# A change to a kernel

A Trainium2 kernel in raw Bass. Each change is traced through the code before it is run; then its result is given, and at the end why.

## The inputs

From the reference program:

~~~python
kernel_name = 'mk_cond_resid_d2_seqx_r2_4a87ed'
_drawn_inputs = setup_inputs
def setup_inputs(seed: int=0):
    np.random.seed(seed)
    _w = jnp.asarray
    def _rec_inputs():
        import jax
        import jax.numpy as jnp
        _rk = jax.random.key(seed)
        x = -0.000125 + 0.9999 * jax.random.normal(jax.random.fold_in(_rk, 1), (4, 1024, 512), jnp.float32)
        _lenS = 1024 - jax.random.randint(jax.random.fold_in(_rk, 7), (4,), 0, max(1, 1024 // 4) + 1, jnp.int32)
        _lenS2 = 1024 - jax.random.randint(jax.random.fold_in(_rk, 8), (4,), 0, max(1, 1024 // 4) + 1, jnp.int32)
        cond_1024 = 0.00513981 + 1.0024 * jax.random.normal(jax.random.fold_in(_rk, 11), (4, 512), jnp.float32)
        return (x, cond_1024)
    x, cond_1024 = _rec_inputs()
    def _L0_cond_setup():
        import jax, jax.numpy as jnp
        import numpy as np
        IN_FEATURES = 512
        OUT_FEATURES = 512
        BATCH = 32
        SEQ = 512
        EPS = 1e-08
        key = jax.random.key(seed)
        k1, k2, k3 = jax.random.split(key, 3)
        Efou = jax.random.normal(k1, (BATCH, SEQ, IN_FEATURES), dtype=jnp.float32)
        y = jax.random.normal(k2, (BATCH, IN_FEATURES), dtype=jnp.float32)
        weight = jax.random.normal(k3, (IN_FEATURES, OUT_FEATURES), dtype=jnp.float32)
        return {'Efou': Efou, 'y': y, 'weight': weight}
    _L0_cond_all = _L0_cond_setup()
    _L0_cond_in = {k: v for k, v in _L0_cond_all.items() if k in ('weight',)}
    del _L0_cond_all
    def _L1_cond_setup():
        import jax, jax.numpy as jnp
        import numpy as np
        D, HS, HE, E, K = (512, 1024, 512, 8, 2)
        B, T = (4, 512)
        N_SHARED = 1
        key = jax.random.key(seed)
        ks = jax.random.split(key, 9)
        g = lambda k, shape, s: jax.random.normal(k, shape, jnp.float32) * s
        return {'x': g(ks[0], (B, T, D), 1.0), 't_emb': g(ks[1], (B, D), 1.0), 'router_W': g(ks[2], (2 * D, E), 0.01), 'router_bias': jnp.zeros((E,), jnp.float32), 'w1': g(ks[3], (D, HS), 0.02), 'w3': g(ks[4], (D, HS), 0.02), 'w2': g(ks[5], (HS, D), 0.02), 'W1e': g(ks[6], (E, D, HE), 0.02), 'W2e': g(ks[7], (E, HE, D), 0.02)}
    _L1_cond_all = _L1_cond_setup()
    _L1_cond_in = {k: v for k, v in _L1_cond_all.items() if k in ('router_W', 'router_bias', 'w1', 'w3', 'w2', 'W1e', 'W2e')}
    del _L1_cond_all
    return {'x': x, 'cond_1024': cond_1024, 'L0_cond_weight': _L0_cond_in['weight'], 'L1_cond_router_W': _L1_cond_in['router_W'], 'L1_cond_router_bias': _L1_cond_in['router_bias'], 'L1_cond_w1': _L1_cond_in['w1'], 'L1_cond_w3': _L1_cond_in['w3'], 'L1_cond_w2': _L1_cond_in['w2'], 'L1_cond_W1e': _L1_cond_in['W1e'], 'L1_cond_W2e': _L1_cond_in['W2e']}
def setup_inputs(seed=0):
    import zlib
    import numpy as np
    out = dict(_drawn_inputs(seed))
    spreads = {'L1_cond_router_bias': (0.0, 0.769)}
    factors = {'L1_cond_router_W': 19.985}
    for name, (base, spread) in spreads.items():
        noise = np.random.default_rng([zlib.crc32(name.encode()), seed]).standard_normal(out[name].shape)
        drawn = base * np.exp(spread * noise) if base else spread * noise
        out[name] = jnp.asarray(drawn.astype(out[name].dtype))
    for name, factor in factors.items():
        out[name] = (out[name] * factor).astype(out[name].dtype)
    return out
~~~

## The kernel

This version passes the check below. Parts that the changes do not touch are left out, as marked.

~~~python
import numpy as np
import concourse.bass as bass
from concourse import mybir
from concourse.alu_op_type import AluOpType as ALU
from contextlib import ExitStack
FP32 = mybir.dt.float32
FP32R = mybir.dt.float32r
INT32 = mybir.dt.int32
ACT = mybir.ActivationFunctionType
AX = mybir.AxisListType
P = 128
BATCH, SEQ, D = 4, 1024, 512
TOK = BATCH * SEQ
DC = D // P
HS = 1024
HC = HS // P
HE = 512
E = 8
K = 2
BLK = 512
NBLK = TOK // BLK
SUB = BLK // P
NT = TOK // P
RING = 4
TILES = K * TOK // P + E - 1
PAIR = 2
PADDED = -(-TILES // PAIR) * PAIR
SLOTS = PADDED * P
TURN_LAG = 2
LAG = TURN_LAG + 1
PADROWS = P
Q = 32
PADS = (SLOTS - K * TOK) // P
ROW = D + 2
XB = 4
EPS = 1e-8
THIRD = 1.0 / 3.0
PIECE = 1024
HALF = DC * D
EP = E * 2 * HALF // PIECE
WRING = 4
HRING = 2 * WRING
KIB = 1024
C_ID, C_TRI, C_ONE, C_THR, C_REV, C_TIX, C_END = 0, 128, 256, 384, 416, 424, 424 + TILES
def piece_at(n, hc):
    if isinstance(n, int) and n < 2:
        half, m = HC // 2 * n, hc
    elif hc % 2 == 0:
        half, m = HC // 4 * (n + 2), hc // 2
    else:
        return None
    return half * 2 + m, half + m // 2, half + (m + 1) // 2, m % 2
def shared_moe_kernel(nc, xT, w0, condT, router_w, router_b, shared_w, expert_w, consts, tokid, padslots, padrows, out):
    ctx = ExitStack()
    with ctx:
        base = -(-nc.sbuf_base // 128) * 128
        def sb(name, shape, dt, kib):
            return nc.alloc_sbuf_tensor_at(name, [P] + shape, dt, offset=base + int(kib * KIB))
        def sem(name):
            return ctx.enter_context(nc.semaphore(name))
        x1t = sb("x1t", [2, DC, BLK], FP32, 0)
        w13h = sb("w13h", [HC, 2, DC, P], FP32R, 16)
        w13l = sb("w13l", [HC, 2, DC, P], FP32R, 48)
        wmh = sb("wmh", [2, DC, D], FP32R, 80)
        wml = sb("wml", [2, DC, D], FP32R, 96)
        w2h = wmh[:, :, :, :].rearrange("p b c n -> p (b c) n")
        w2l = wml[:, :, :, :].rearrange("p b c n -> p (b c) n")
        xin = sb("xin", [2, DC, BLK], FP32, 144)
        we = sb("we", [WRING, 2, 2, 2, DC // 2, D], FP32R, 0)
        ehl = sb("ehl", [2, 2, PIECE], FP32R, 0)
        eraw = sb("eraw", [2, 2, PIECE], FP32, 0)
        xh = sb("xh", [2, DC, BLK], FP32R, 128)
        xl = sb("xl", [2, DC, BLK], FP32R, 112)
        xg = sb("xg", [RING, SUB, P], FP32, 144)
        xgth = sb("xgth", [2, DC, P], FP32R, 152)
        xgtl = sb("xgtl", [2, DC, P], FP32R, 156)
        hid = sb("hid", [RING, HE], FP32, 184)
        hturn = sb("hturn", [RING, SUB, P], FP32, 160)
        hidt = sb("hidt", [2, DC, P], FP32, 140)
        hidth = sb("hidth", [2, DC, P], FP32R, 132)
        hidtl = sb("hidtl", [2, DC, P], FP32R, 136)
        ys = sb("ys", [RING, D], FP32, 176)
        xrow = sb("xrow", [XB, ROW], FP32, 192)
        xgt = sb("xgt", [2, DC, P], FP32, 192)
        row2 = sb("row2", [2, PADDED], INT32, 196)
        x1tok = sb("x1tok", [BLK // Q, DC, Q], FP32, 168)
        w0sq = sb("w0sq", [DC, D], FP32, 160)
        xres = sb("xres", [SUB, D], FP32, 160)
        outst = sb("outst", [SUB, D], FP32, 168)
        condp = sb("condp", [DC, BATCH, E], FP32, 179)
        logq = sb("logq", [NT, Q], FP32, 180)
        gh = sb("gh", [2, BLK], FP32R, 176)
        gl = sb("gl", [2, BLK], FP32R, 180)
        w0s = sb("w0s", [DC, D], FP32, 184)
        sil = sb("sil", [2, BLK], FP32, 184)
        gm = sb("gm", [2, BLK], FP32, 188)
        wraw = sb("wraw", [2, 1024], FP32, 192)
        rt = sb("rt", [8, NT * E], FP32, 192)
        at = [200.125]
        def small(name, shape, dt=FP32):
            n = 1
            for s in shape:
                n *= s
            t = sb(name, shape, dt, at[0])
            at[0] += -(-n * 4 // 32) * 32 / KIB
            assert base + at[0] * KIB <= nc.sbuf_usable_end
            return t
        cst = small("cst", [C_END])
        ident, tri, ones = cst[:, C_ID:C_ID + P], cst[:, C_TRI:C_TRI + P], cst[:, C_ONE:C_ONE + P]
        rw = small("rw", [2 * DC, E])
        rwide = rw[:, :, :].rearrange("p c e -> p (c e)")
# ... lines 112 to 119 left out
        score = small("score", [NT, E])
        tid = small("tid", [NT], INT32)
        rec = small("rec", [K, NT, 2], INT32)
        sadr = small("sadr", [K, NT], INT32)
        padr = small("padr", [PADS], INT32)
        pad = small("pad", [3, 2 * E])
        slot = small("slot", [PADDED, 2], INT32)
        turn_of = small("turn_of", [TILES], INT32)
        place_of = small("place_of", [TILES], INT32)
        loads = small("loads", [3, E], INT32)
        o8 = small("o8", [8, E])
        e8 = small("e8", [6, E])
        s32 = small("s32", [8, NT])
        pairs = [ctx.enter_context(nc.psum_tensor(f"banks{2 * i}", [P, 2, 512], FP32)) for i in range(4)]
# ... lines 134 to 138 left out
        x1t_d = nc.dram_tensor("x1t_d", [NBLK, P, DC, BLK], FP32)
        x1_d = nc.dram_tensor("x1_d", [TOK, D], FP32)
        xs_d = nc.dram_tensor("xs_d", [SLOTS, ROW], FP32)
        we_d = nc.dram_tensor("we_d", [EP, P, 2, PIECE], FP32R)
        xs_rec = xs_d[0:SLOTS, D:ROW].rearrange("(t r j) c -> j r t c", r=Q, j=SUB).bitcast(INT32)
        small_in = sem("small_in")
        cond_in = sem("cond_in")
# ... lines 146 to 166 left out
        gh_ready, gl_ready = sem("gh_ready"), sem("gl_ready")
        down_done, o_done = sem("down_done"), sem("o_done")
        xres_in, out_stored = sem("xres_in"), sem("out_stored")
        step = sem("step")
        mask_done, rank_mm, rank_done = sem("mask_done"), sem("rank_mm"), sem("rank_done")
        sadr_done, slots_in, tables_done = sem("sadr_done"), sem("slots_in"), sem("tables_done")
        er_in = [sem(f"er_in{j}") for j in range(2)]
        eh_ready, el_ready = sem("eh_ready"), sem("el_ready")
        ehl_out = [sem(f"ehl_out{j}") for j in range(2)]
        we_in = [sem(f"we_in{i}") for i in range(HRING)]
        weights_in = sem("weights_in")
        xrow_in = [sem(f"xrow_in{b}") for b in range(XB)]
        xrow_out = [sem(f"xrow_out{b}") for b in range(XB)]
        rec_put, pad_done, zero_in, pad_out = sem("rec_put"), sem("pad_done"), sem("zero_in"), sem("pad_out")
        xg_in = [sem(f"xg_in{j}") for j in range(2)]
        xturn_done, hturn_done, mm1_done, mm2_done = sem("xturn_done"), sem("hturn_done"), sem("mm1_done"), sem("mm2_done")
        xgth_done, hidth_done = sem("xgth_done"), sem("hidth_done")
        xgt_done, hid_done, hidt_done = sem("xgt_done"), sem("hid_done"), sem("hidt_done")
        h_moved = [sem(f"h_moved{k}") for k in range(RING)]
        ys_done = sem("ys_done")
        halved = sem("halved")
        added = [sem(f"added{h}") for h in range(2)]
        block = ctx.enter_context(nc.Block())
        @block.sync
        def _(sp):
            for j in range(2):
                sp.sem_inc(x1t_out[j], 16)
                sp.sem_inc(ehl_out[j], 16)
            sp.dma_start(cnd[:, :, :], condT).then_inc(cond_in, 16)
            for c in range(DC):
                sp.dma_start(w0s[:, c, :], w0[:, c, :]).then_inc(w0_in[c], 16)
            sp.sem_inc(xin_in[0], 16)
            sp.dma_start(rw[:, :, :], router_w).then_inc(small_in, 16)
            sp.dma_start(cst[:, :], consts).then_inc(small_in, 16)
            sp.dma_start(rb[:, :], router_b).then_inc(small_in, 16)
            sp.dma_start(tid[:, :], tokid).then_inc(small_in, 16)
            sp.dma_start(xin[:, 1], xT[1]).then_inc(xin_in[1], 16)
            for j in range(2):
                sp.dma_start(wraw[:, j, :], shared_w[j]).then_inc(wraw_in[j], 16)
            sp.dma_start(out[TOK:TOK + PADROWS, :], padrows).then_inc(pads_in, 16)
# ... lines 207 to 225 left out
            def load_res(n):
                sp.wait_ge(o_done, 4 * n)
                sp.wait_ge(x1_out, 16 * (P // Q) * (n + 1))
                sp.dma_start(xres[:, :, :], x1_d[bass.ds(n * BLK, BLK), :].rearrange("(s p) d -> p s d", p=P)).then_inc(xres_in, 16)
            def store_out(n):
                sp.wait_ge(o_done, 4 * n + 4)
                sp.dma_start(out[bass.ds(n * BLK, BLK), :].rearrange("(s p) d -> p s d", p=P), outst[:, :, :]).then_inc(out_stored, 16)
            def store_x1(n):
                sp.wait_ge(x1_turned, DC * (n + 1))
                for g in range(P // Q):
                    sp.dma_start(x1_d[n * BLK:(n + 1) * BLK, g * P:(g + 1) * P].rearrange("(a t) d -> t a d", t=Q),
                                 x1tok[g * Q:(g + 1) * Q].rearrange("p a c n -> p a (c n)")).then_inc(x1_out, 16)
            def load_x1t(n, j):
                sp.wait_ge(xh_ready, 4 * (NBLK + n + 1))
                sp.wait_ge(xl_ready, 4 * (NBLK + n + 1))
                sp.wait_ge(x1_turned, DC * (n + 1))
                sp.dma_start(xin[:, j], x1t_d[bass.ds(n + 2, 1)].rearrange("a p c t -> p (a c) t")).then_inc(xin_in[j], 16)
            def move_piece(n, hc):
                q, _, half, j = piece_at(n, hc)
                if q + 1 < EP:
                    sp.wait_ge(ehl_out[1 - j], 16 * half + 16)
                    sp.dma_start(eraw[:, 1 - j, 1], expert_w[q + 1]).then_inc(er_in[1 - j], 16)
                sp.wait_ge(el_ready, q + 1)
                sp.dma_start(we_d[q].rearrange("p s n -> p (s n)").bitcast(FP32), ehl[:, j].bitcast(FP32)).then_inc(ehl_out[j], 16)
# ... lines 250 to 263 left out
            def table(row_, r, most):
                return sp.value_load(loads[0:1, row_, r:r + 1], min_val=0, max_val=most)
            def load_weight(i, e, place):
                sp.dma_start(we[:, place, i % 2].rearrange("p a h s c n -> p (a h) (s c n)").bitcast(FP32),
                             we_d[bass.ds(e * 4 + i % 2 * 2, 2)].rearrange("h p s n -> p h (s n)").bitcast(FP32)).then_inc(we_in[i % HRING], 16)
            def load_in_parts(i, e, place):
                for q in range(4):
                    sp.dma_start(we[:, bass.ds(place, 1), i % 2, q // 2, q % 2].rearrange("p a c n -> p (a c n)").bitcast(FP32),
                                 we_d[bass.ds(e * 4 + i % 2 * 2 + q // 2, 1), :, q % 2].rearrange("a p n -> p (a n)").bitcast(FP32)).then_inc(we_in[i % HRING], 16)
                    sp.wait_ge(we_in[i % HRING], 16 + 16 * (q + 1))
                sp.sem_inc(weights_in, 1)
            def weight_loaded(i):
                sp.wait_ge(we_in[i % HRING], 16 * (i // HRING) + 16)
                sp.sem_inc(weights_in, 1)
            sp.wait_ge(tables_done, 3)
            first = [table(0, r, E - 1) for r in range(WRING)]
# ... lines 280 to 291 left out
            for b in range(XB):
                sp.wait_ge(xrow_out[b], 16 * (K * NT // XB))
            for j in range(RING // PAIR):
                for g in range(P // Q):
                    sp.dma_start(xg[g * Q:(g + 1) * Q, j * PAIR:(j + 1) * PAIR].rearrange("p t a n -> p (t a) n"),
                                 xs_d[j * PAIR * P:(j + 1) * PAIR * P, g * P:(g + 1) * P].rearrange("(a r) d -> r a d", r=Q)).then_inc(xg_in[j], 16)
            for j in range(SUB):
                sp.dma_start(slot[j * Q:(j + 1) * Q], xs_rec[j]).then_inc(slots_in, 16)
            sp.wait_ge(ab_done, HC * NBLK)
            load_weight(1, first[0], slice(0, 1))
            store_out(NBLK - 1)
            weight_loaded(1)
            for i in range(2, HRING):
                load_weight(i, first[i // 2], slice(i // 2, i // 2 + 1))
                weight_loaded(i)
            for r in range(WRING, E):
                e, place, over = table(0, r, E - 1), table(1, r, WRING - 1), table(2, r, TILES)
                sp.wait_ge(mm2_done, over + 1)
                for i in (2 * r, 2 * r + 1):
                    load_in_parts(i, e, place)
            sp.wait_ge(pads_in, 16)
            sp.wait_ge(out_stored, 16 * NBLK)
            for h in range(2):
                sp.wait_ge(added[h], 16 * TILES)
        @block.tensor
        def _(pe):
            pe.sem_inc(lin_done, 1)
            pe.sem_inc(mm2_done, 1)
            def demodulation():
                pe.wait_ge(prep, 2)
                pe.wait_ge(square_done, DC)
                for o in range(DC):
                    for c in range(DC):
                        last = pe.matmul(misc_ps[:, o * BATCH:(o + 1) * BATCH], w0sq[:, c, o * P:(o + 1) * P], modsq[:, c, :],
                                         start=(c == 0), stop=(c == DC - 1))
                last.then_inc(misc_done, 1)
            def condition_logits():
                pe.wait_ge(prep, 3)
                pe.wait_ge(small_in, 64)
                for c in range(DC):
                    last = pe.matmul(misc_ps[:, 16:16 + BATCH * E], ones, condp[:, c].rearrange("p b e -> p (b e)"),
                                     start=(c == 0), stop=(c == DC - 1))
                last.then_inc(misc_done, 1)
            def part(n, o, c, j):
                ps = lin_ps[(DC * n + o) % 5][:, :]
                w_hi, w_lo = wmh[:, 0, c, o * P:(o + 1) * P], wml[:, 0, c, o * P:(o + 1) * P]
                pe.matmul(ps, w_hi, xh[:, j, c, :], start=(c == 0), stop=False)
                pe.matmul(ps, w_hi, xl[:, j, c, :], start=False, stop=False)
                return pe.matmul(ps, w_lo, xh[:, j, c, :], start=False, stop=(c == DC - 1))
            def first_linear():
                for c in range(DC):
                    pe.wait_ge(wml_ready, c + 1)
                    pe.wait_ge(xl_ready, c + 1)
                    for o in range(DC):
                        last = part(0, o, c, 0)
                        if c == DC - 1:
                            last.then_inc(lin_done, 1)
                    if c == DC - 2:
                        demodulation()
            def linear(n, j):
                for o in range(DC):
                    if DC * n + o >= 5:
                        pe.wait_ge(x1t_done, DC * n + o - 5 + 1 + 2)
                    for c in range(DC):
                        if o == 0:
                            pe.wait_ge(xl_ready, 4 * n + c + 1)
                        last = part(n, o, c, j)
                    last.then_inc(lin_done, 1)
            def logits(n, j):
                for o in range(DC):
                    pe.wait_ge(x1t_done, 4 * n + o + 1 + 2)
                    for s in range(SUB):
                        last = pe.matmul(log_ps[s * Q:(s + 1) * Q, n // 4, n % 4 * P:(n % 4 + 1) * P], rwide[:, o * E:o * E + Q],
                                         x1t[:, j, o, s * P:(s + 1) * P], start=(o == 0), stop=(o == DC - 1))
                last.then_inc(log_done, 1)
# ... lines 367 to 384 left out
            def down(n, hc):
                q = HC * n + hc
                pe.wait_ge(gl_ready, q + 1)
                if hc == 0:
                    pe.wait_ge(o_done, 4 * n)
                k = hc % 2
                for s in range(SUB):
                    g_hi, g_lo = gh[:, k, s * P:(s + 1) * P], gl[:, k, s * P:(s + 1) * P]
                    pe.matmul(o_ps[s][:, :], g_hi, w2h[:, hc, :], start=(hc == 0), stop=False)
                    pe.matmul(o_ps[s][:, :], g_hi, w2l[:, hc, :], start=False, stop=False)
                    last = pe.matmul(o_ps[s][:, :], g_lo, w2h[:, hc, :], start=False, stop=(hc == HC - 1))
                last.then_inc(down_done, 1)
            def shared_block(n, j):
                for hc in range(HC):
                    up(n, hc, j)
                    if hc:
                        down(n, hc - 1)
                    else:
                        down(n - 1, HC - 1)
# ... lines 404 to 430 left out
            def product(ps, high, low, place, m, midway):
                for c in range(DC):
                    if c == 2:
                        midway()
                    w_hi, w_lo = (we[:, bass.ds(place, 1), m, c // 2, part, c % 2, :].rearrange("p a n -> p (a n)") for part in range(2))
                    pe.matmul(ps, high[:, c, :], w_hi, start=(c == 0), stop=False)
                    pe.matmul(ps, high[:, c, :], w_lo, start=False, stop=False)
                    last = pe.matmul(ps, low[:, c, :], w_hi, start=False, stop=(c == DC - 1))
                return last
            expert_of = [None] * TILES
            def look_up(t):
                if t < TILES:
                    expert_of[t] = (pe.value_load(turn_of[0:1, t:t + 1], min_val=0, max_val=E - 1),
                                    pe.value_load(place_of[0:1, t:t + 1], min_val=0, max_val=WRING - 1))
            def matmul1(t):
                turn, place = expert_of[t]
                pe.wait_ge(weights_in, 2 * turn + 1)
                pe.wait_ge(xgt_done, t + 1 + 2)
                pe.wait_ge(hid_done, t + 1)
                product(h_ps[t % 2][:, :], xgth[:, t % 2], xgtl[:, t % 2], place, 0, lambda: look_up(t + 1)).then_inc(mm1_done, 1)
            def matmul2(t):
                turn, place = expert_of[t]
                pe.wait_ge(weights_in, 2 * turn + 2)
                pe.wait_ge(hidt_done, t + 1 + 2)
                pe.wait_ge(ys_done, t + 1)
                product(y_ps[t % 2][:, :], hidth[:, t % 2], hidtl[:, t % 2], place, 1, lambda: None).then_inc(mm2_done, 1)
            pe.wait_ge(tables_done, 3)
            pe.wait_ge(gm_done, HC * NBLK - 1 + 2)
            look_up(0)
            down(NBLK - 1, HC - 1)
            pe.wait_ge(gm_done, HC * NBLK + 2)
            for t in range(TILES + LAG):
                if t < TILES:
                    matmul1(t)
                if t == LAG:
                    pe.wait_ge(o_done, SUB * NBLK)
                if t >= LAG:
                    matmul2(t - LAG)
        @block.scalar
        def _(act):
            act.sem_inc(hid_done, 2)
            def x_high(j, c, scale=1.0):
                act.activation(xh[:, j, c, :], xin[:, j, c, :], ACT.Copy, scale=scale).then_inc(xh_ready, 1)
# ... lines 474 to 492 left out
            def w2_high(g):
                act.wait_ge(wraw_in[g % 2], 16 * ((HC + g) // 2) + 16)
                act.wait_ge(lin_done, DC * NBLK + 1)
                act.activation(w2h[:, 2 * g:2 * g + 2, :].rearrange("p b n -> p (b n)"), wraw[:, g % 2, :],
                               ACT.Copy).then_inc(w_high, 1)
            w2_high(0)
            def gate(n, hc):
                act.wait_ge(ab_done, HC * n + hc + 1)
                act.activation(sil[:, hc % 2, :], a_ps[hc % 2][:, :], ACT.Silu).then_inc(sil_done, 1)
            def hidden_high(n, hc):
                act.wait_ge(gm_done, HC * n + hc + 1 + 2)
                act.activation(gh[:, hc % 2, :], gm[:, hc % 2, :], ACT.Copy).then_inc(gh_ready, 1)
            def next_high(n, hc, j, turn):
                if hc == 2:
                    act.wait_ge(xin_in[(j + 1) % 2], 16 * turn + 16)
                    act.wait_ge(ab_done, HC * n)
                if 2 <= hc < 2 + DC:
                    x_high((j + 1) % 2, hc - 2)
            def piece_high(n, hc):
                if piece_at(n, hc):
                    _, half, _, j = piece_at(n, hc)
                    act.wait_ge(er_in[j], 16 * half + 16)
                    act.activation(ehl[:, j, 0], eraw[:, j, 1], ACT.Copy).then_inc(eh_ready, 1)
            def block_steps(n, j, turn, pieces=True):
                for hc in range(HC):
                    gate(n, hc)
                    if turn is not None:
                        next_high(n, hc, j, turn)
                    hidden_high(n, hc)
                    if pieces:
                        piece_high(n, hc)
# ... lines 524 to 537 left out
            block_steps(NBLK - 2, 0, NBLK - 1, False)
            block_steps(NBLK - 1, 1, None, False)
            def load_pair(m):
                if m >= PADDED // PAIR:
                    return
                act.wait_ge(xturn_done, PAIR * (m - 1))
                for g in range(P // Q):
                    act.dma_start(xg[g * Q:(g + 1) * Q, m % 2 * PAIR:(m % 2 + 1) * PAIR].rearrange("p t a n -> p (t a) n"),
                                  xs_d[m * PAIR * P:(m + 1) * PAIR * P, g * P:(g + 1) * P].rearrange("(a r) d -> r a d", r=Q)).then_inc(xg_in[m % 2], 16)
            def x_high_of(t):
                act.wait_ge(xturn_done, t + 1)
                act.activation(xgth[:, t % 2], xgt[:, t % 2], ACT.Copy).then_inc(xgth_done, 1)
            def hidden(t):
                act.wait_ge(mm1_done, t + 1)
                if t >= RING:
                    act.wait_ge(hturn_done, t - RING + 1)
                act.activation(hid[:, t % RING, :].rearrange("p (g c n) -> p c g n", g=SUB, n=Q),
                               h_ps[t % 2][:, :].rearrange("p (c g n) -> p c g n", g=SUB, n=Q), ACT.Gelu).then_inc(hid_done, 1)
            def move_h(t):
                act.wait_ge(hid_done, t + 1 + 2)
                for g in range(P // Q):
                    act.dma_start(hturn[g * Q:(g + 1) * Q, t % RING], hid[:, t % RING, g * P:(g + 1) * P]).then_inc(h_moved[t % RING], 16)
            def h_high_of(t):
                act.wait_ge(hturn_done, t + 1)
                if t >= 2:
                    act.wait_ge(mm2_done, t - 2 + 1 + 1)
                act.activation(hidth[:, t % 2], hidt[:, t % 2], ACT.Copy).then_inc(hidth_done, 1)
            x_high_of(0)
            load_pair(2)
            for t in range(TILES + TURN_LAG):
                if t + 1 < TILES:
                    if t:
                        act.wait_ge(mm1_done, t)
                    x_high_of(t + 1)
                if t < TILES:
                    hidden(t)
                    if t == 0:
                        act.wait_ge(o_done, SUB * NBLK)
                    move_h(t)
                if t >= TURN_LAG:
                    h_high_of(t - TURN_LAG)
                if t % 2:
                    load_pair((t + 1) // 2 + 2)
        @block.vector
        def _(dve):
            steps = [0]
            def then(ins):
                steps[0] += 1
                ins.then_inc(step, 1)
                dve.wait_ge(step, steps[0])
            dve.sem_inc(x1t_done, 2)
            dve.sem_inc(gm_done, 2)
            dve.sem_inc(xgt_done, 2)
            dve.sem_inc(hidt_done, 2)
            dve.sem_inc(ys_done, 2)
            dve.wait_ge(cond_in, 16)
            dve.tensor_scalar(mod[:, :, :], cnd[:, :, :], float(np.float32(1.0) / np.sqrt(np.float32(D))), None, ALU.mult).then_inc(prep, 1)
            dve.wait_ge(prep, 1)
            dve.tensor_tensor(modsq[:, :, :], mod[:, :, :], mod[:, :, :], ALU.mult).then_inc(prep, 1)
            def x_low(m, j, c):
                dve.wait_ge(xh_ready, DC * m + c + 1)
                dve.tensor_tensor(xl[:, j, c, :], xin[:, j, c, :], xh[:, j, c, :].bitcast(FP32), ALU.subtract).then_inc(xl_ready, 1)
            def scaled_low(m, c):
                dve.wait_ge(xh_ready, DC * m + c + 1)
                dve.scalar_tensor_tensor(xl[:, m % 2, c, :], xin[:, m % 2, c, :], mod[:, c, m // 2:m // 2 + 1],
                                         xh[:, m % 2, c, :].bitcast(FP32), ALU.mult, ALU.subtract).then_inc(xl_ready, 1)
            for c in range(DC):
                dve.wait_ge(wmh_ready, c + 1)
                dve.tensor_tensor(wml[:, 0, c, :], w0s[:, c, :], wmh[:, 0, c, :].bitcast(FP32), ALU.subtract).then_inc(wml_ready, 1)
                scaled_low(0, c)
            for c in range(DC):
# ... lines 609 to 612 left out
            dve.wait_ge(misc_done, 1)
            dve.tensor_scalar(dvar[:, :, :].rearrange("p c b -> p (c b)"), misc_ps[:, 0:DC * BATCH], EPS, None,
                              ALU.add).then_inc(prep, 1)
            dve.wait_ge(root, 2)
# ... lines 617 to 621 left out
            for n in range(NBLK):
# ... lines 623 to 637 left out
                w_hi = w13h[:, n].rearrange("p m c n -> p (m c n)").bitcast(FP32)
                dve.tensor_tensor(w13l[:, n].rearrange("p m c n -> p (m c n)"), wraw[:, j, :], w_hi, ALU.subtract).then_inc(w_split, 1)
            def w2_low(g):
                dve.wait_ge(w_high, HC + g + 1)
                dve.tensor_tensor(w2l[:, 2 * g:2 * g + 2, :].rearrange("p b n -> p (b n)"), wraw[:, g % 2, :],
                                  w2h[:, 2 * g:2 * g + 2, :].rearrange("p b n -> p (b n)").bitcast(FP32),
                                  ALU.subtract).then_inc(w_split, 1)
            w2_low(0)
            dve.wait_ge(misc_done, 2)
# ... lines 647 to 653 left out
            def product(n, hc):
                dve.wait_ge(sil_done, HC * n + hc + 1)
                dve.scalar_tensor_tensor(gm[:, hc % 2, :], sil[:, hc % 2, :], THIRD, b_ps[hc % 2][:, :], ALU.mult, ALU.mult).then_inc(gm_done, 1)
            def hidden_low(n, hc):
                dve.wait_ge(gh_ready, HC * n + hc + 1)
                dve.tensor_tensor(gl[:, hc % 2, :], gm[:, hc % 2, :], gh[:, hc % 2, :].bitcast(FP32), ALU.subtract).then_inc(gl_ready, 1)
            def output(n):
                dve.wait_ge(down_done, HC * (n + 1))
                dve.wait_ge(xres_in, 16 * (n + 1))
                dve.wait_ge(x1_out, 16 * (P // Q) * (NBLK if isinstance(n, int) and n > NBLK - 2 else n + 2))
                for s in range(SUB):
                    dve.tensor_tensor(outst[:, s, :].rearrange("p (c g n) -> p c g n", c=DC, n=Q),
                                      o_ps[s][:, :].rearrange("p (c g n) -> p c g n", c=DC, n=Q),
                                      xres[:, s, :].rearrange("p (g c n) -> p c g n", c=DC, n=Q), ALU.add).then_inc(o_done, 1)
            def turn_x1(n, j, c):
                if c == 0:
                    if isinstance(n, int) and n < 2:
                        if n:
                            dve.wait_ge(x1_out, 16 * (P // Q) * n)
                    else:
                        dve.wait_ge(out_stored, 16 * (n - 1))
                dve.transpose(x1tok[:, :, c, :], xin[:, j, c, :].rearrange("p (a t) -> p a t", t=Q)).then_inc(x1_turned, 1)
            def block_step(n, hc, j, more):
                product(n, hc)
                if more and 2 <= hc < 2 + DC:
                    x_low(NBLK + n + 1, (j + 1) % 2, hc - 2)
                hidden_low(n, hc)
                if more and hc in (4, 5):
                    turn_x1(n + 1, (j + 1) % 2, 2 * hc - 8)
                    turn_x1(n + 1, (j + 1) % 2, 2 * hc - 7)
            def row(r, shape=(NT, E), dt=None):
                v = rt[:, r, :] if dt is None else rt[:, r, :].bitcast(dt)
                return v.rearrange("p (a b) -> p a b", b=shape[1])
            def per_tile(v):
                return v.unsqueeze(2).to_broadcast([P, NT, E])
            def per_expert(v):
                return v.unsqueeze(1).to_broadcast([P, NT, E])
            SEL, KEY, CHOICE, MASK = 0, 1, (2, 3), 4
            rev = cst[:, C_REV:C_REV + E]
            def choose(k):
                then(dve.tensor_reduce(s32[:, 0, :], row(SEL), AX.X, ALU.max))
                then(dve.tensor_tensor(row(KEY), row(SEL), per_tile(s32[:, 0, :]), ALU.is_equal))
                then(dve.tensor_tensor(row(KEY), row(KEY), per_expert(rev), ALU.mult))
                then(dve.tensor_reduce(s32[:, 0, :], row(KEY), AX.X, ALU.max))
                then(dve.tensor_tensor(row(CHOICE[k]), row(KEY), per_tile(s32[:, 0, :]), ALU.is_equal))
                then(dve.tensor_tensor(row(KEY), score[:, :, :], row(CHOICE[k]), ALU.mult))
                then(dve.tensor_reduce(s32[:, 1 + k, :], row(KEY), AX.X, ALU.add))
                if k == 0:
                    then(dve.scalar_tensor_tensor(row(SEL), row(CHOICE[0]), -3.0e38, row(SEL), ALU.mult, ALU.add))
            def token_ids():
                quarter, part = s32[:, 3, :].bitcast(INT32), s32[:, 4, :].bitcast(INT32)
                then(dve.tensor_scalar(quarter, tid[:, :], 5, Q // 8 - 1, ALU.logical_shift_right, ALU.bitwise_and))
                then(dve.tensor_scalar(part, tid[:, :], 7, SUB - 1, ALU.logical_shift_right, ALU.bitwise_and))
                then(dve.tensor_tensor(quarter, quarter, part, ALU.subtract))
                then(dve.tensor_scalar(part, quarter, float(P - Q), None, ALU.mult))
                for k in range(K):
                    then(dve.tensor_tensor(rec[:, k, :, 0], part, tid[:, :], ALU.add))
# ... lines 711 to 721 left out
            WITHIN, TOTAL, PING, PONG, POS = 0, 1, 5, 6, 7
            def scan_tiles():
                src = TOTAL
                for d, dst in ((1, PING), (2, PONG), (4, PING), (8, PONG), (16, PING)):
                    dve.tensor_copy(row(dst)[:, 0:d, :], row(src)[:, 0:d, :])
                    then(dve.tensor_tensor(row(dst)[:, d:NT, :], row(src)[:, d:NT, :], row(src)[:, 0:NT - d, :], ALU.add))
                    src = dst
# ... lines 729 to 743 left out
            def pad_rows():
# ... lines 745 to 753 left out
                for d in (1, 2, 4, 8):
                    dve.tensor_copy(dst[:, 0:d], src[:, 0:d])
                    then(dve.tensor_tensor(dst[:, d:E + 1], src[:, d:E + 1], src[:, 0:E + 1 - d], ALU.add))
                    src, dst = dst, src
                then(dve.tensor_tensor(begin[:, 0:E + 1], begin[:, 0:E + 1], src[:, 0:E + 1], ALU.subtract))
                then(dve.tensor_copy(place, tid[:, 0:PADS]))
                then(dve.tensor_tensor(grid, place.unsqueeze(2).to_broadcast([P, PADS, E + 1]),
# ... lines 761 to 765 left out
            def slot_rows():
                for k in range(K):
                    then(dve.tensor_tensor(row(PONG), row(CHOICE[k]), row(POS), ALU.mult))
                    then(dve.tensor_reduce(s32[:, 0, :], row(PONG), AX.X, ALU.add))
                    then(dve.tensor_copy(sadr[:, k, :], s32[:, 0, :]))
                    dve.sem_inc(sadr_done, 1)
            def turns():
                some, upto, place, last, turn = (o8[:, r, :] for r in (0, 1, 2, 3, 4))
                index = cst[:, C_TIX:C_TIX + E]
                then(dve.tensor_scalar(some, e8[:, 0, :], 0.5, None, ALU.is_gt))
                src = 0
                for d, dst in ((1, 2), (2, 3), (4, 1)):
                    dve.tensor_copy(o8[:, dst, 0:d], o8[:, src, 0:d])
                    then(dve.tensor_tensor(o8[:, dst, d:E], o8[:, src, d:E], o8[:, src, 0:E - d], ALU.add))
                    src = dst
                used = o8[:, 1, E - 1:E]
                then(dve.tensor_tensor(turn, index, upto, ALU.subtract))
                then(dve.tensor_scalar(turn, turn, used, None, ALU.add))
                then(dve.scalar_tensor_tensor(last, upto, -1.0, turn, ALU.add, ALU.subtract))
                then(dve.tensor_tensor(last, last, some, ALU.mult))
                then(dve.tensor_tensor(turn, turn, last, ALU.add))
                then(dve.tensor_scalar(last, index, used, None, ALU.min))
                then(dve.tensor_scalar(place, last, float(WRING), float(-WRING), ALU.is_ge, ALU.mult))
                then(dve.tensor_tensor(place, place, last, ALU.add))
                dve.tensor_copy(loads[:, 1, :], place)
                match = rt[:, PING, 0:E * E].rearrange("p (a b) -> p a b", b=E)
                def pick(row_, wanted, values):
                    then(dve.tensor_tensor(match, turn.unsqueeze(1).to_broadcast([P, E, E]),
                                           wanted.unsqueeze(2).to_broadcast([P, E, E]), ALU.is_equal))
                    then(dve.tensor_tensor(match, match, values.unsqueeze(1).to_broadcast([P, E, E]), ALU.mult))
                    then(dve.tensor_reduce(o8[:, 5, :], match, AX.X, ALU.add))
                    return dve.tensor_copy(loads[:, row_, :], o8[:, 5, :])
                then(pick(0, last, index))
                then(dve.tensor_scalar(last, last, float(-WRING), None, ALU.add))
                pick(2, last, e8[:, 1, :]).then_inc(tables_done, 1)
            def tile_tables():
                then(dve.tensor_scalar(o8[:, 7, :], o8[:, 0, :], -2.0 * TILES, 2.0 * TILES, ALU.mult, ALU.add))
                then(dve.tensor_tensor(o8[:, 7, :], o8[:, 7, :], e8[:, 1, :], ALU.add))
                then(dve.tensor_scalar(o8[:, 6, :], o8[:, 1, :], -1.0, None, ALU.add))
                cmp_ = rt[0:1, PING:PING + 3, :].rearrange("p a b -> p (a b)")[:, 0:TILES * E].rearrange("p (t e) -> p t e", e=E)
                then(dve.tensor_tensor(cmp_, o8[0:1, 7, :].unsqueeze(1).to_broadcast([1, TILES, E]),
                                       cst[0:1, C_TIX:C_TIX + TILES].unsqueeze(2).to_broadcast([1, TILES, E]), ALU.is_le))
                turn, place = rt[0:1, WITHIN, 0:TILES], rt[0:1, TOTAL, 0:TILES]
                then(dve.tensor_reduce(turn, cmp_, AX.X, ALU.add))
                then(dve.tensor_scalar(turn, turn, o8[0:1, 6, E - 1:E], None, ALU.min))
                dve.tensor_copy(turn_of[0:1, :], turn).then_inc(tables_done, 1)
                then(dve.tensor_scalar(place, turn, float(WRING), float(-WRING), ALU.is_ge, ALU.mult))
                dve.tensor_tensor(place_of[0:1, :], place, turn, ALU.add).then_inc(tables_done, 1)
            def piece_low(n, hc):
                if piece_at(n, hc):
                    q, _, _, j = piece_at(n, hc)
                    dve.wait_ge(eh_ready, q + 1)
                    dve.tensor_tensor(ehl[:, j, 1], eraw[:, j, 1], ehl[:, j, 0].bitcast(FP32), ALU.subtract).then_inc(el_ready, 1)
            for hc in range(HC):
                block_step(0, hc, 0, True)
# ... lines 821 to 833 left out
            for hc in range(HC):
# ... lines 835 to 841 left out
                if hc == 4:
                    dve.wait_ge(rank_mm, 1)
                    then(dve.tensor_copy(rt[:, WITHIN:TOTAL + 1, :].rearrange("p a b -> p (a b)"), rank_ps[:, :]))
                    dve.sem_inc(rank_done, 1)
                    scan_tiles()
                if hc == 5:
# ... lines 848 to 860 left out
                            output(2 * h + j - 1)
                        piece_low(2 * h + j, hc)
            for n in (NBLK - 2, NBLK - 1):
                for hc in range(HC):
                    block_step(n, hc, n % 2, n < NBLK - 1)
                    if hc == 0:
                        output(n - 1)
            def turn_x(t):
                if t % PAIR == 0:
                    dve.wait_ge(xg_in[t // PAIR % 2], 16 * (P // Q) * (t // RING + 1))
                if t >= 2:
                    dve.wait_ge(xgt_done, t - 2 + 1 + 2)
                dve.transpose(xgt[:, t % 2].rearrange("p c (a r) -> p a c r", r=Q),
                              xg[:, t % RING].rearrange("p a (c n) -> p a c n", n=Q)).then_inc(xturn_done, 1)
            def take_x(t):
                dve.wait_ge(xgth_done, t + 1)
                dve.tensor_tensor(xgtl[:, t % 2], xgt[:, t % 2], xgth[:, t % 2].bitcast(FP32), ALU.subtract).then_inc(xgt_done, 1)
            def turn_h(t):
                dve.wait_ge(h_moved[t % RING], 16 * (P // Q) * (t // RING + 1))
                if t >= 2:
                    dve.wait_ge(hidt_done, t - 2 + 1 + 2)
                dve.transpose(hidt[:, t % 2].rearrange("p c (a r) -> p a c r", r=Q),
                              hturn[:, t % RING].rearrange("p a (c n) -> p a c n", n=Q)).then_inc(hturn_done, 1)
            def take_h(t):
                dve.wait_ge(hidth_done, t + 1)
                dve.tensor_tensor(hidtl[:, t % 2], hidt[:, t % 2], hidth[:, t % 2].bitcast(FP32), ALU.subtract).then_inc(hidt_done, 1)
            def take_y(t):
                dve.wait_ge(mm2_done, t + 1 + 1)
                if t >= RING:
                    for h in range(2):
                        dve.wait_ge(added[h], 16 * (t + 1 - RING))
                dve.tensor_scalar(ys[:, t % RING, :], y_ps[t % 2][:, :], slot[:, t, 1:2].bitcast(FP32), None, ALU.mult).then_inc(ys_done, 1)
            turn_x(0)
            turn_x(1)
            take_x(0)
            output(NBLK - 1)
            for t in range(TILES + LAG + 1):
                if t == 1:
                    dve.wait_ge(slots_in, 16 * SUB)
                    for h in range(2):
                        dve.tensor_scalar(row2[:, h, :], slot[:, :, 0], 2.0, float(h), ALU.mult, ALU.add).then_inc(halved, 1)
                if t > LAG:
                    take_y(t - LAG - 1)
                if t + 1 < TILES:
                    take_x(t + 1)
                if t + 2 < TILES:
                    turn_x(t + 2)
                if 0 <= t - TURN_LAG < TILES:
                    turn_h(t - TURN_LAG)
                    take_h(t - TURN_LAG)
        @block.gpsimd
        def _(pool):
            IO = bass.IndirectOffsetOnAxis
            def load_row(i):
                n, a = i // SUB, i % SUB
                if a == 0:
                    pool.wait_ge(x1_out, 16 * (P // Q) * (n + 1))
                pool.dma_start(xrow[:, i % XB, 0:D],
                               x1_d[n * BLK:(n + 1) * BLK, :].rearrange("(s a t) d -> a s t d", a=SUB, t=Q)[a]).then_inc(xrow_in[i % XB], 16)
            def put_row(i, k):
                b, turn = i % XB, i // XB
                if k == 0:
                    pool.wait_ge(xrow_in[b], 16 * turn + 16)
                else:
                    pool.wait_ge(xrow_out[b], 16 * (K * turn + k))
                pool.tensor_copy(xrow[:, b, D:ROW].bitcast(INT32), rec[:, k, i, :]).then_inc(rec_put, 1)
                pool.wait_ge(rec_put, K * (i - i % 2) + 2 * k + i % 2 + 1)
                pool.indirect_dma_start(xs_d[:, :], IO(sadr[:, k, i:i + 1], 0), xrow[:, b, :], None).then_inc(xrow_out[b], 16)
            def row_free(i):
                pool.wait_ge(xrow_out[i % XB], 16 * K * (i // XB + 1))
            for c in range(DC):
                pool.wait_ge(w0_in[c], 16)
                pool.tensor_tensor(w0sq[:, c, :], w0s[:, c, :], w0s[:, c, :], ALU.mult).then_inc(square_done, 1)
            pool.wait_ge(tables_done, 3)
            pool.wait_ge(sadr_done, K)
            pool.wait_ge(pad_done, 1)
            pool.dma_start(xrow[:, XB - 1, 0:D], padrows).then_inc(zero_in, 16)
            pool.dma_start(xrow[:, XB - 1, D:ROW].bitcast(INT32), padslots[:, 0:2]).then_inc(zero_in, 16)
            for i in range(XB - 1):
                load_row(i)
            pool.wait_ge(zero_in, 32)
            for g in range(PADS):
                if g:
                    pool.wait_ge(pad_out, 16 * g)
                pool.indirect_dma_start(xs_d[:, :], IO(padr[:, g:g + 1], 0), xrow[:, XB - 1, :], None).then_inc(pad_out, 16)
            pool.wait_ge(pad_out, 16 * PADS)
            load_row(XB - 1)
            for i in range(0, NT, 2):
                for k in range(K):
                    put_row(i, k)
                    put_row(i + 1, k)
                for m in (i, i + 1):
                    if m + XB < NT:
                        row_free(m)
                        load_row(m + XB)
            pool.wait_ge(halved, 2)
            out_half = out.rearrange("t (h d) -> (t h) d", h=2)
            def scatter(t):
                pool.wait_ge(ys_done, t + 1 + 2)
                for h in range(2):
                    if t:
                        pool.wait_ge(added[h], 16 * t)
                    pool.indirect_dma_start(out_half, IO(row2[:, h, t:t + 1], 0), ys[:, t % RING, h * D // 2:(h + 1) * D // 2], None,
                                            compute_op=ALU.add).then_inc(added[h], 16)
            pool.wait_ge(out_stored, 16 * NBLK)
            for t in range(TILES):
                scatter(t)
def _by_partition(a, chunks):
    a = a.reshape(*a.shape[:-2], chunks, P, a.shape[-1])
    return np.ascontiguousarray(np.swapaxes(a, -3, -2))
def _constants():
    c = np.zeros((P, C_END), np.float32)
    c[:, C_ID:C_ID + P] = np.eye(P)
    c[:, C_TRI:C_TRI + P] = np.triu(np.ones((P, P)), 1)
    c[:, C_ONE:C_ONE + P] = 1.0
    c[:, C_THR:C_THR + NT] = P * np.arange(NT)
    c[:, C_REV:C_REV + E] = E - np.arange(E)
    c[:, C_TIX:C_TIX + TILES] = np.arange(TILES)
    tokid = (P * np.arange(NT)[None, :] + np.arange(P)[:, None]).astype(np.int32)
    pads = np.zeros((P, PADDED, 2), np.int32)
    pads[:, :, 0] = TOK + np.arange(P)[:, None]
    return c, tokid, pads.reshape(P, 2 * PADDED)
def kernel(**inputs):
    import concourse.bacc as bacc
# ... lines 985 to 1006 left out
    args = {n: nc.dram_tensor(n, v.shape, mybir.dt.from_np(v.dtype), kind="ExternalInput").ap() for n, v in arrays.items()}
    out = nc.dram_tensor("out", (TOK + PADROWS, D), FP32, kind="ExternalOutput").ap()
# ... lines 1009 to 1012 left out
~~~

## The check

Each version is built for the chip and then run in the instruction-level simulator with its race detector on. The run must end, and the outputs must be finite and agree with the reference within bounds. A version can fail by a data race, a semaphore race, a deadlock, NaN or inf, wrong values, a read of memory that it has not written, or a refusal by the build. The simulator fills memory that was never written with NaN and refuses most reads of bytes that still belong to an earlier tile.

## Change 1, to the kernel above

~~~diff
--- before.py
+++ after.py
@@ -26,7 +26,7 @@
 PAIR = 2
 PADDED = -(-TILES // PAIR) * PAIR
 SLOTS = PADDED * P
-TURN_LAG = 2
+TURN_LAG = 3
 LAG = TURN_LAG + 1
 PADROWS = P
 Q = 32
@@ -75,14 +75,15 @@
         xgth = sb("xgth", [2, DC, P], FP32R, 152)
         xgtl = sb("xgtl", [2, DC, P], FP32R, 156)
         hid = sb("hid", [RING, HE], FP32, 184)
-        hturn = sb("hturn", [RING, SUB, P], FP32, 160)
+        hturn = sb("hturn", [2, SUB, PAIR, P], FP32, 160)
         hidt = sb("hidt", [2, DC, P], FP32, 140)
         hidth = sb("hidth", [2, DC, P], FP32R, 132)
         hidtl = sb("hidtl", [2, DC, P], FP32R, 136)
         ys = sb("ys", [RING, D], FP32, 176)
         xrow = sb("xrow", [XB, ROW], FP32, 192)
         xgt = sb("xgt", [2, DC, P], FP32, 192)
-        row2 = sb("row2", [2, PADDED], INT32, 196)
+        wait_for = sb("wait_for", [TILES], INT32, 196)
+        same = sb("same", [TILES], INT32, 196.5)
         x1tok = sb("x1tok", [BLK // Q, DC, Q], FP32, 168)
         w0sq = sb("w0sq", [DC, D], FP32, 160)
         xres = sb("xres", [SUB, D], FP32, 160)
@@ -182,10 +183,10 @@
         xturn_done, hturn_done, mm1_done, mm2_done = sem("xturn_done"), sem("hturn_done"), sem("mm1_done"), sem("mm2_done")
         xgth_done, hidth_done = sem("xgth_done"), sem("hidth_done")
         xgt_done, hid_done, hidt_done = sem("xgt_done"), sem("hid_done"), sem("hidt_done")
-        h_moved = [sem(f"h_moved{k}") for k in range(RING)]
+        h_moved = [sem(f"h_moved{k}") for k in range(2)]
         ys_done = sem("ys_done")
-        halved = sem("halved")
-        added = [sem(f"added{h}") for h in range(2)]
+        waits_done, scatter_free = sem("waits_done"), sem("scatter_free")
+        added = [sem(f"added{j}") for j in range(2)]
         block = ctx.enter_context(nc.Block())
         @block.sync
         def _(sp):
@@ -311,8 +312,8 @@
                     load_in_parts(i, e, place)
             sp.wait_ge(pads_in, 16)
             sp.wait_ge(out_stored, 16 * NBLK)
-            for h in range(2):
-                sp.wait_ge(added[h], 16 * TILES)
+            for j in range(2):
+                sp.wait_ge(added[j], 16 * ((TILES - j + 1) // 2))
         @block.tensor
         def _(pe):
             pe.sem_inc(lin_done, 1)
@@ -553,10 +554,11 @@
                     act.wait_ge(hturn_done, t - RING + 1)
                 act.activation(hid[:, t % RING, :].rearrange("p (g c n) -> p c g n", g=SUB, n=Q),
                                h_ps[t % 2][:, :].rearrange("p (c g n) -> p c g n", g=SUB, n=Q), ACT.Gelu).then_inc(hid_done, 1)
-            def move_h(t):
-                act.wait_ge(hid_done, t + 1 + 2)
+            def move_h(m):
+                n = min(PAIR, TILES - m * PAIR)
+                act.wait_ge(hid_done, m * PAIR + n + 2)
                 for g in range(P // Q):
-                    act.dma_start(hturn[g * Q:(g + 1) * Q, t % RING], hid[:, t % RING, g * P:(g + 1) * P]).then_inc(h_moved[t % RING], 16)
+                    act.dma_start(hturn[g * Q:(g + 1) * Q, m % 2, :, 0:n], hid[:, m % 2 * PAIR:m % 2 * PAIR + n, g * P:(g + 1) * P]).then_inc(h_moved[m % 2], 16)
             def h_high_of(t):
                 act.wait_ge(hturn_done, t + 1)
                 if t >= 2:
@@ -571,9 +573,10 @@
                     x_high_of(t + 1)
                 if t < TILES:
                     hidden(t)
-                    if t == 0:
+                    if t == 1:
                         act.wait_ge(o_done, SUB * NBLK)
-                    move_h(t)
+                    if t % PAIR == PAIR - 1 or t == TILES - 1:
+                        move_h(t // PAIR)
                 if t >= TURN_LAG:
                     h_high_of(t - TURN_LAG)
                 if t % 2:
@@ -876,20 +879,26 @@
                 dve.wait_ge(xgth_done, t + 1)
                 dve.tensor_tensor(xgtl[:, t % 2], xgt[:, t % 2], xgth[:, t % 2].bitcast(FP32), ALU.subtract).then_inc(xgt_done, 1)
             def turn_h(t):
-                dve.wait_ge(h_moved[t % RING], 16 * (P // Q) * (t // RING + 1))
+                if t % PAIR == 0:
+                    dve.wait_ge(h_moved[t // PAIR % 2], 16 * (P // Q) * (t // RING + 1))
                 if t >= 2:
                     dve.wait_ge(hidt_done, t - 2 + 1 + 2)
                 dve.transpose(hidt[:, t % 2].rearrange("p c (a r) -> p a c r", r=Q),
-                              hturn[:, t % RING].rearrange("p a (c n) -> p a c n", n=Q)).then_inc(hturn_done, 1)
+                              hturn[:, t // PAIR % 2, :, t % PAIR].rearrange("p a (c n) -> p a c n", n=Q)).then_inc(hturn_done, 1)
             def take_h(t):
                 dve.wait_ge(hidth_done, t + 1)
                 dve.tensor_tensor(hidtl[:, t % 2], hidt[:, t % 2], hidth[:, t % 2].bitcast(FP32), ALU.subtract).then_inc(hidt_done, 1)
             def take_y(t):
                 dve.wait_ge(mm2_done, t + 1 + 1)
                 if t >= RING:
-                    for h in range(2):
-                        dve.wait_ge(added[h], 16 * (t + 1 - RING))
+                    dve.wait_ge(added[t % 2], 16 * ((t - RING) // 2 + 1))
                 dve.tensor_scalar(ys[:, t % RING, :], y_ps[t % 2][:, :], slot[:, t, 1:2].bitcast(FP32), None, ALU.mult).then_inc(ys_done, 1)
+            def scatter_waits():
+                then(dve.tensor_scalar(same[0:1, :], cst[0:1, C_TIX:C_TIX + TILES], 1.0, None, ALU.add))
+                then(dve.tensor_scalar(same[0:1, :], same[0:1, :], 1, 255, ALU.logical_shift_right, ALU.bitwise_and))
+                then(dve.tensor_scalar(wait_for[0:1, :], same[0:1, :], 16.0, None, ALU.mult))
+                then(dve.tensor_tensor(same[0:1, 1:TILES], turn_of[0:1, 1:TILES], turn_of[0:1, 0:TILES - 1], ALU.is_equal))
+                dve.scalar_tensor_tensor(wait_for[0:1, 1:TILES], same[0:1, 1:TILES], -16.0, wait_for[0:1, 1:TILES], ALU.mult, ALU.add).then_inc(waits_done, 1)
             turn_x(0)
             turn_x(1)
             take_x(0)
@@ -897,8 +906,7 @@
             for t in range(TILES + LAG + 1):
                 if t == 1:
                     dve.wait_ge(slots_in, 16 * SUB)
-                    for h in range(2):
-                        dve.tensor_scalar(row2[:, h, :], slot[:, :, 0], 2.0, float(h), ALU.mult, ALU.add).then_inc(halved, 1)
+                    scatter_waits()
                 if t > LAG:
                     take_y(t - LAG - 1)
                 if t + 1 < TILES:
@@ -953,15 +961,19 @@
                     if m + XB < NT:
                         row_free(m)
                         load_row(m + XB)
-            pool.wait_ge(halved, 2)
-            out_half = out.rearrange("t (h d) -> (t h) d", h=2)
+            pool.wait_ge(waits_done, 1)
             def scatter(t):
+                if t > 1:
+                    pool.wait_ge(added[t % 2], 16 * (t // 2))
+                if 0 < t < 3:
+                    pool.wait_ge(added[(t - 1) % 2], 16)
+                elif t:
+                    landed = pool.value_load(wait_for[0:1, t:t + 1], min_val=16, max_val=16 * (TILES // 2 + 2))
+                    pool.wait_ge(added[(t - 1) % 2], landed)
+                    pool.sem_inc(scatter_free, 1)
                 pool.wait_ge(ys_done, t + 1 + 2)
-                for h in range(2):
-                    if t:
-                        pool.wait_ge(added[h], 16 * t)
-                    pool.indirect_dma_start(out_half, IO(row2[:, h, t:t + 1], 0), ys[:, t % RING, h * D // 2:(h + 1) * D // 2], None,
-                                            compute_op=ALU.add).then_inc(added[h], 16)
+                pool.indirect_dma_start(out[:, :], IO(slot[:, t, 0:1], 0), ys[:, t % RING, :], None,
+                                        compute_op=ALU.add).then_inc(added[t % 2], 16)
             pool.wait_ge(out_stored, 16 * NBLK)
             for t in range(TILES):
                 scatter(t)
~~~

### Trace

1. The diff in order.
   - TURN_LAG goes from 2 to 3, so LAG goes from 3 to 4.
   - `hturn` becomes `[2, SUB, PAIR, P]`, still 8 KiB at 160.
   - `row2` is gone. `wait_for` (196) and `same` (196.5) are new, INT32.
   - `h_moved` goes from 4 semaphores to 2. `halved` is replaced by `waits_done` and `scatter_free`. `added` is now indexed by tile parity.
   - The final sp waits are altered.
   - `move_h` works per pair, and the act wait on `o_done` moves to t == 1.
   - `turn_h` and `take_y` have new waits, and `scatter_waits` is added.
   - pool `scatter` does one full-row accumulate per tile, indexed by `slot[:, t, 0:1]`, with a register wait.

2. Sizes: TILES = 64+7 = 71, PADDED = 72, PADS = (9216-8192)/128 = 8. `wait_for` and `same` take 284 bytes each. They lie at 196..196.28 and 196.5..196.78 KiB, clear of each other and of `xgt` (192..196). They overlap `xrow`, but sp waits for every `xrow_out` before loading `xg`. DVE passes `xg_in` in `turn_x(0)` before `scatter_waits`, so those bytes are free.

3. Is the paired move shaped correctly? The destination is [32, 4, n, 128] and the source [128, n, 128]. Source partition 4r+a maps to (r, a), as before. `turn_h` reads `hturn[:, t // PAIR % 2, :, t % PAIR]`, which is [128, 4, 128]. The last move is m = 35 with n = 1. Layout agrees.

4. Does `move_h(m)` overwrite an unread `hturn`? It follows `hidden(2m+1)`, which waited `hturn_done >= 2m-2`, so tiles up to 2m-3 are turned, both members of pair m-2. For m = 35, `hidden(70)` waits 67, so tile 66 is turned, and only index 0 (tile 66's bytes) is rewritten. `h_moved[m%2]` reaches 64 per pair, and the wait is `64*(t//4+1)`. Tile 4 waits 128 on semaphore 0, the second pair there. No gap.

5. Does moving the `o_done` wait expose memory? `hidden(1)` now precedes it and writes `hid` slot 1, 186..188, which is `sil[1]`. `hidden(1)` needs mm1, and PE issued that after `gm_done >= HC*NBLK+2`, so every read of `sil` is over. `hturn` over `xres` is first written by `move_h(0)`, after the wait at t == 1. Both stand.

6. Lag 4, can it deadlock? `matmul1(t)` needs `hidden(t-2)`, which needs `turn_h(t-6)`. `turn_h(t-3)` needs a move issued by act iteration t-2 at the latest. `matmul2(t-4)` needs `take_h(t-4)`, in DVE iteration t-1. `h_high_of(i-3)` needs mm2 of tile i-5, in PE iteration i-1. `take_y(t-5)` needs mm2 of PE iteration t-1. These resolve. One tighter case is the load for turn r, which waits for mm2 of the last tile of turn r-4. With three turns of one tile each between, that tile is t-4 and its matmul2 now comes after `matmul1(t)`. This needs three consecutive experts with at most 128 of 8192 assignments, against a mean of 1024, so it is improbable here.

7. Are the values in `scatter_waits` legal and right? cst[C_TIX+t]+1 into INT32, shift right by 1, mask 255, times 16 gives 16*((t+1)//2). Shift and mask act on INT32 in and out, as in `token_ids`. `same` becomes 1 where `turn_of[t] == turn_of[t-1]`, and 16 is then subtracted. Each dependent step is under `then`. `turn_of` was written long before, and pool waited `tables_done` before the `xrow_out` chain that reached DVE through sp and `xg_in`. For t = 3 the value is 16 or 32, and for t = 70 it is 544 or 560, within bounds 16..592. pool waits `waits_done`. That also covers `slot`, since DVE waited `slots_in` first.

8. Semaphore race on `added`? `scatter(t)` waits `added[t%2] >= 16*(t//2)`, so tile t-2 has landed before t is issued, and one DMA at a time is in flight per semaphore. `take_y(4)` waits 16 on `added[0]`, and tile 2's DMA was issued only after tile 0 reached 16. The final waits are 16*36 and 16*35, correct for 71 tiles. The ys slot of tile t-4 is free when rewritten.

9. Which scatters may now overlap? With different turns the wait is 16*((t+1)//2), so tile t-1 has landed. With equal turns tile t-1 may still be in flight. Does equal `turn_of` mean disjoint rows of `out`? For real rows of one expert it does, since a token selects an expert once.

10. What is `turn_of` past the last used tile? `tile_tables` counts ends at or below t, then takes the minimum with `o8[0:1, 6, E-1:E]`, which is used-1. So an all-padding tile carries the last expert's turn and reads as "same". (Parts of `pad_rows` and `e8` are left out.) Used tiles number sum ceil(n_e/128), between 64 and 71. With eight uneven experts about four tiles' worth is padding in tails, so about 68 are used and tiles such as 69 and 70 hold padding only.

11. Where do padding rows go? `pads[:, :, 0] = TOK + np.arange(P)`, so each pad record names row TOK + partition. The eight groups of 128 reuse the same 128 rows of `out`. With 128 pads filling a tile, tiles 69 and 70 name largely or wholly the same rows 4096..4223.

12. Scatter 70 by hand: `added[0] >= 16*35` covers tiles 0..68. `landed = 16*35-16 = 544`, already met by tile 67. `ys_done >= 73` concerns DVE only, and `take_y(70)` waits for tile 66. Nothing waits for tile 69. Both are accumulating DMAs into the same DRAM rows. The Trainium skill (DMA: Bandwidth & Descriptors) states that an accumulate reads its destination and writes later, with nothing holding the bytes, and that one queue gives no order. Removed with the old code was `wait_ge(added[h], 16 * t)`, which ordered exactly this. The last expert's partly padded tile and the next tile have the same defect.

13. Would it surface as wrong values instead? The padding gates and rows are zero, so zeros are added to rows outside the result, and numbers stay right. Only the race detector objects. Disjoint indirect rows in flight already occur in `put_row`, so same-expert real tiles need not be flagged.

14. Forecast: the one fault found is two unordered accumulates into shared padding rows, met near the end of the run unless all 71 tiles are used. The lag deadlock is remote. A data race is expected. The doubt is whether the detector counts two same-queue accumulates as ordered.

Verdict before the run: it fails with a data race (chance of passing: 33 in 100).

### Result

The version failed with a data race.

~~~text
RaceCondition: Single-core race (core 0)
READ(out) without proper synchronization with prior op WRITE(out) that updates added1 to 528, but this READ only waited on added1 >= 512. Both are SDMA packets (numbered per (queue, engine) ring, over the whole run, in the order their producers registered them): prior is packet #171 on SWDGE queue 0 (qPoolDynamic) engine 0; current is packet #172 on SWDGE queue 0 (qPoolDynamic) engine 0: same ring (engine 0), but no packet from #171 up to (not including) #172 carries DMB, and a bit on the later packet itself orders nothing before it. Remedy: DMB on the earlier packet (or one between them) if t [cut]
Prior Instruction I-18423 :  PL DMACopy out=[dt.float32@out_set:[[512, 4224], [1, 512]]] in=[dt.float32@ys_68_set+512:[[2048, 128], [1, 512]], dt.int32@slot_102_set+130:[[144, 128], [1, 1]], R[Pool_last_index_18421]] queue=qPoolDynamic mode=Copy oob_is_err=True cce_op=AluOpType.add single_packet=False ant_dge_precooked=False  update:S[added1]+=16
Current Instruction I-18439 :  PL DMACopy out=[dt.float32@out_set:[[512, 4224], [1, 512]]] in=[dt.float32@ys_68_set+1024:[[2048, 128], [1, 512]], dt.int32@slot_102_set+132:[[144, 128], [1, 1]], R[Pool_last_index_18437]] queue=qPoolDynamic mode=Copy oob_is_err=True cce_op=AluOpType.add single_packet=False ant_dge_precooked=False  update:S[added0]+=16
~~~

## Trying a fix

Steps 10 to 12 found this fault, here one pair earlier: slot offset 132 is tile 66, and 528 on `added1` is tile 65's completion. The waited 512 is 16*33-16, so `same` was 1. `same` must also require a real row at tile t's first slot.

~~~diff
--- before.py
+++ after.py
@@ -899,4 +899,5 @@
                 then(dve.tensor_scalar(wait_for[0:1, :], same[0:1, :], 16.0, None, ALU.mult))
                 then(dve.tensor_tensor(same[0:1, 1:TILES], turn_of[0:1, 1:TILES], turn_of[0:1, 0:TILES - 1], ALU.is_equal))
+                then(dve.scalar_tensor_tensor(same[0:1, 1:TILES], slot[0:1, 1:TILES, 0], float(TOK - 1), same[0:1, 1:TILES], ALU.is_le, ALU.mult))
                 dve.scalar_tensor_tensor(wait_for[0:1, 1:TILES], same[0:1, 1:TILES], -16.0, wait_for[0:1, 1:TILES], ALU.mult, ALU.add).then_inc(waits_done, 1)
             turn_x(0)
~~~

Partition 0 of `slot` holds each tile's first record, so an all-padding tile has a row of at least TOK there and waits for its predecessor. Tile 66 then waits for 528; tiles 69 and 70 wait for 560, inside the bound. Same-expert real tiles keep their overlap. `slots_in` and `then` order the added instruction. The main doubt is whether the detector also objects to disjoint same-expert rows, but none was reported before tile 66. Chance of passing: 85 in 100.

The patched version passed the check.

The run confirms that equal turns with an all-padding tile were the fault (not run on a chip). The patch cures it: such a tile now waits for its predecessor, giving up only that overlap. That an expert's padding lies only behind its real rows, so that testing the first slot is enough, rests partly on lines left out of `pad_rows`. "Here one pair earlier" is wrong: step 12 worked tiles 69 and 70, the message names 65 and 66, four tiles earlier. That 66 is all padding is inferred, not printed. Step 6's load wait for turn r-4 remains open.

## Why change 1 failed

Equal turns do not imply disjoint rows. `tile_tables` clamps every tile past the last used one to the last turn, and `_constants` gives pads only the rows `TOK + np.arange(P)`, repeated for all eight groups.

The deciding rule is in the Trainium skill's DMA page: an accumulate reads its destination and writes later, and sharing a ring does not order a later read after an earlier write. The old kernel had `wait_ge(added[h], 16 * t)` there.

The race is real on a chip too. By the printed code it would only lose additions of zero to rows from `TOK` on, so no result is harmed (not run).

The trace in hindsight. The forecast of the trace was right. Steps 10 to 12 decided it.

Step 10's "about 68 are used" was a guess, and likely wrong. With 68 used, the first clash would be tiles 67 and 68 at the earliest, while the message points to 66 used tiles, or to 65 if the last of them were full. Step 12 worked tiles 69 and 70 by hand; its sums (560, 544, 73) recount correctly. Its closing remark on the last expert's partly padded tile is the likely reported pair.

The doubt in step 14 is settled: the checker does not count two same-queue accumulates into the same rows as ordered by their queue. Step 6's possible deadlock at lag 4 remains in the patched version and did not occur on these inputs.

To carry over. When a wait between accumulating DMAs is relaxed on a key such as an equal expert turn, check that the key implies disjoint destination rows for padding entries and clamped table values too, not only for real rows.
